# Gated graph aggregation by sorted edges, then slice-token attention over nodes

A Trainium2 kernel in raw Bass, and a series of changes to it. Each change is traced through the code, then its result is given.

The kernel holds 106250 edges in 128 rows of 832 columns and sorts them by the node block they are summed into, in 26 groups of 32 columns. For each group the vector engine builds flags, ranks and one-hot matrices, the tensor engine counts and places entries by matmul in PSUM, the scalar engine copies the runs out, and the pool queue scatters them to the DRAM table `srt`. From group 9 on, the early tiles are summed alongside: `fetch1` gathers gated rows, `select1` builds a selection matrix in one of 18 slots of `S`, `segment1` multiplies the two into bank 6 or 7, and `evac` stores each block's sums. Ordering between engines is by explicit semaphores such as `s_S`, `s_seg`, `s_row` and `s_put`, and `step` makes an engine wait for its own instruction.

## The inputs

The reference program's inputs, by name, type and shape:

~~~text
x: float32 [6250, 256]
src: int32 [106250]
dst: int32 [106250]
edge_weight: float32 [106250]
L0_gnn_W: float32 [256, 256]
L0_gnn_a1: float32 [256, 1]
L0_gnn_a2: float32 [256, 1]
L0_ffn_W_fx: float32 [256, 512]
L0_ffn_b_fx: float32 [512]
L0_ffn_W_x: float32 [256, 512]
L0_ffn_b_x: float32 [512]
L0_ffn_W_slice: float32 [64, 64]
L0_ffn_b_slice: float32 [64]
L0_ffn_W_q: float32 [64, 64]
L0_ffn_W_k: float32 [64, 64]
L0_ffn_W_v: float32 [64, 64]
L0_ffn_W_out: float32 [512, 256]
L0_ffn_b_out: float32 [256]
L0_ffn_temperature: float32 [1, 8, 1, 1]
~~~

## The kernel

This version passes the check below. Parts that the changes do not touch are left out, as marked.

~~~python
import numpy as np
from contextlib import ExitStack
import concourse.bass as bass
from concourse import mybir
F32 = mybir.dt.float32
BF16 = mybir.dt.bfloat16
I32 = mybir.dt.int32
U8 = mybir.dt.uint8
ALU = mybir.AluOpType
ACT = mybir.ActivationFunctionType
AX = mybir.AxisListType
P = 128
N = 6250
F = 256
E = 106250
NB = -(-N // P)
TAIL = N - (NB - 1) * P
ECOL = E // P
EREST = E - ECOL * P
EC = -(-(ECOL + 1) // 32) * 32
T1 = 6
PB1 = T1 * P + P
NT1 = NB * T1
TS = 12
TQ = TS + 1
T = NT1 + NB * TQ
OV = -(-(E // P + NB) // 2) * 2
PB = TQ * P + P
OFF = NB * PB1
LL = OFF + NB * PB + OV * P + (EC - ECOL) * P
SL = 18
RING = SL - 1
CH = 4
GC = 32
HC = GC // 2
RUN = 80
NG = EC // GC
HS = HC + 1
VB = 2 * NB
G1 = 8
STEPS = {2: range(0, 4), 3: range(4, 9), 4: range(9, 14), 5: range(14, 19), 6: range(19, 24), 7: range(24, 25)}
WG = 3
H = 8
G = 64
D = 64
HG = H * G
NP2 = H // 2
GW = F + 1
U = 8
Q = 7
assert NB % Q == 0
EPS = 1e-5
SCALE = float(D) ** -0.5
ds = bass.ds
class Chain:
    def __init__(self, eng, sem):
        self.eng, self.sem, self.n, self.loop, self.per = eng, sem, 0, 0, 0
    def __call__(self, ins):
        ins.then_inc(self.sem, 1)
        self.n += 1
        self.eng.wait_ge(self.sem, self.loop + self.n)
        return self
    def enter(self, i, first, per):
        self.loop = (i - first) * per
    def leave(self, count, per):
        self.loop = 0
        self.n += (count - 1) * per
def build(nc, x, src, dst, ew, W, a1, a2, W_fx, b_fx, W_x, b_x, W_slice, b_slice, W_q, W_k, W_v,
          W_out, b_out, temp, out, gtab, srt, ovs):
    with ExitStack() as ctx:
        def sb(name, shape, dt=F32):
            return ctx.enter_context(nc.sbuf_tensor(name, shape, dt))
        def sem(name):
            return ctx.enter_context(nc.semaphore(name))
        bank = [ctx.enter_context(nc.psum_tensor(f"bank{i}", [P, 512], F32)) for i in range(8)]
# ... lines 76 to 80 left out
        RW = max(SL * GW, 4736)
        SW = max(SL * P, 2308)
# ... lines 83 to 85 left out
        S = S_t[:, 0:SL * P].rearrange("p (u r) -> p u r", r=P)
        class Carve:
            def __init__(self, t, at, end):
                self.t, self.at, self.end = t, at, end
            def __call__(self, n, dt=F32):
                v = self.t[:, self.at:self.at + n]
                self.at += n
                assert self.at <= self.end
                return v if dt == F32 else v.bitcast(dt)
        carve = Carve(big, NB * GW, 4 * NB * P)
        rowi = carve(EC, I32)
        coli = carve(EC, I32)
        packew = carve(2 * EC)
        packf, ewf = packew[:, 0:EC], packew[:, EC:2 * EC]
        hif = carve(EC)
        hib = carve(EC // 2, BF16)
        rankf = carve(EC)
        slotf = carve(EC)
        scan = carve(EC)
        sloti = carve(EC, I32)
        tmpi = carve(EC, I32)
        zeros = carve(LL // P)
        cnt, ntf, ctf, base = carve(NB), carve(NB), carve(NB), carve(NB)
        nti = carve(NB, I32)
        first = carve(NB)
        limit = carve(NB)
# ... lines 112 to 115 left out
        carve = Carve(rows_t, 0, RW)
        mask = carve(EC // 4, U8)
        onesb = carve(EC // 2, BF16)
        lower = carve(P)
        carve = Carve(rows_t, 2048 + 1024, RW)
# ... lines 121 to 130 left out
        iota1 = carve(P)
        ring1 = carve(NT1, I32)
        lof1 = carve(NT1)
        carve = Carve(big, 0, NB * GW)
        hot_s = [carve(HC * RUN).rearrange("p (j s) -> p j s", s=RUN) for k in range(2)]
        hot_v = [carve(HC * VB).rearrange("p (j v b) -> p j v b", v=2, b=NB) for k in range(2)]
        def halved(t, j=HS):
            return t.rearrange("p (b h j) -> p b h j", h=2, j=j)
        flags = [carve(NB * HS, BF16) for k in range(2)]
        flags4 = [halved(t) for t in flags]
        folded = [carve(NB * HC // 2, BF16).rearrange("p (b h j) -> p b h j", h=2, j=HC // 2) for k in range(2)]
        reset = carve(NB * HS, BF16)
        run = carve(NB * HS, BF16)
        run4 = halved(run)
        reset2 = bank[3][:, 0:25 * HS]
        vals2 = bank[4][:, 0:2 * GC].rearrange("p (v j) -> p v j", j=GC)
        rank2 = bank[4][:, 2 * GC:3 * GC]
        buckets = halved(carve(NB * HC, BF16), HC)
        prod = carve(NB * HC, BF16)
        cntp = [carve(2 * NB, BF16).rearrange("p (h v b) -> p h v b", h=2, v=2) for k in range(2)]
        runs = [carve(2 * RUN)[0:VB, :] for k in range(2)]
        neededf = carve(NB)[0:1, :]
        sumf = carve(NB)[0:1, :]
        firstc, firstd = carve(1), carve(1)
        over = carve(1)
        oneb = carve(1, BF16)
        carve = Carve(rows_t, 0, RW)
        offi = carve(OV, I32)
        iota_t = carve(OV)
# ... lines 160 to 210 left out
        RI, ZD, ZA, EX, LG, LD, VA, LV, RS, NW, NM = range(11)
# ... lines 212 to 214 left out
        def col(n):
            return bc[:, n:n + 1]
# ... lines 217 to 229 left out
        def pairs(t, n=P):
            return t.rearrange("p (c n) -> p c n", n=n)
# ... lines 232 to 361 left out
        for i, w in enumerate((W_q, W_k, W_v)):
            late += [(W3[k * G:(k + 1) * G, i, k * G:(k + 1) * G], w) for k in range(2)]
        LAST = NB - 1
        def turn(n):
            return n % SL
        def turns(n):
            return n // SL + 1
        def before(n):
            return n - SL + 1
        def slot(b, u):
            return (b * TS + u) % RING if u < TS else SL - 1
        def filled(b, u):
            return (b * TS + u) // RING + 1 + (NT1 + SL - 1 - slot(b, u)) // SL
        def order(b, u):
            return NT1 + b * TQ + u
        def freed(b, u):
            if u == TS and b:
                return order(b - 1, TS) + 1
            n = b * TS + u - RING
            if u < TS and n >= 0:
                return order(n // TS, n % TS) + 1
            s = slot(b, u)
            return s + ((NT1 - 1 - s) // SL) * SL + 1
        built = [(0, u) for u in range(TQ)] + [(1, u) for u in range(5)]
        for b in range(NB):
            built += [(b + 1, u) for u in range(5, TQ) if b + 1 < NB] + [(b + 2, u) for u in range(5) if b + 2 < NB]
        SEEN = {t: NT1 + i + 1 for i, t in enumerate(built)}
        def blocks(p):
            return [b for b in (2 * p, 2 * p + 1) if b < NB]
        early = {g: (max(0, 16 * (g - G1 - 1)), max(0, 16 * (g - G1))) for g in range(G1, NG)}
        EARLY = early[NG - 1][1]
        LAG, SLAG = 9, 5
        def share(g, late):
            lo, hi = (max(0, n - late) for n in early[g])
            cuts = [lo + (hi - lo) * i // 4 for i in range(5)]
            return [range(cuts[i], cuts[i + 1]) for i in range(4)]
        block = ctx.enter_context(nc.Block())
        @block.sync
        def _(sp):
            sp.wait_ge(s_clear, 1)
            for t, a in ((rowi, src), (coli, dst), (ewf, ew)):
                sp.dma_start(t[:, 0:ECOL], a[0:P * ECOL].rearrange("(p j) -> p j", p=P)).then_inc(s_edge, 16)
                sp.dma_start(t[0:EREST, ECOL:ECOL + 1],
                             a[P * ECOL:E].rearrange("(p j) -> p j", j=1)).then_inc(s_edge, 16)
            sp.wait_ge(s_clear, 3)
            sp.wait_ge(s_zero, 1)
            for k in range(2):
                sp.dma_start(srt[k * LL:k * LL + OFF + NB * PB, :].rearrange("(p t) o -> p (t o)", p=P),
# ... lines 410 to 414 left out
            def store_g(b, k):
                sp.wait_ge(s_gt, b + 1)
                sp.dma_start(gtab[ds(b * P, P), :], Gt[:, k, :]).then_inc(s_gd[k], 16)
# ... lines 418 to 420 left out
            store_g(LAST, 0)
            def half(lo, hi, sem):
                for k in range(2):
                    d = srec[:, k, lo * T1:hi * T1].rearrange("p (b t) -> p b t", t=T1)
                    a = srt[k * LL + lo * PB1:k * LL + hi * PB1, :].rearrange("(b q) o -> b (q o)", q=PB1)
                    sp.dma_start(d, a[:, 0:T1 * P].rearrange("b (p t) -> p b t", t=T1)).then_inc(sem, 16)
            sp.wait_ge(s_run, 32 * G1)
            half(0, CH, s_list[0])
            half(CH, NB, s_list[1])
            sp.wait_ge(s_slow, 1)
            slow = sp.to_reg(sp.value_load(slowi[0:1, 0:1], min_val=0, max_val=1))
            sp.wait_ge(s_run, 32 * NG)
            with sp.If_ne(slow, 0):
                for k in range(2):
# ... lines 435 to 437 left out
                for k in range(2):
                    sp.wait_ge(s_scat[k], 32 * EC // 2)
            def lists(lo, hi, sem):
                for k in range(2):
                    d = srec[:, k, NT1 + lo * TQ:NT1 + hi * TQ].rearrange("p (b t) -> p b t", t=TQ)
# ... lines 443 to 461 left out
            def load_ov(b, k, start=False):
                if not start:
                    sp.wait_ge(s_ev, b - 1)
                sp.dma_start(ovr[:, k, :], ovs[:, ds(b, 1), :].rearrange("p o w -> p (o w)")).then_inc(s_ov[k], 16)
# ... lines 466 to 475 left out
            def store_o(b, k, n=P):
                sp.wait_ge(s_os, b + 1)
                sp.dma_start(out[ds(b * P, n), :], ot[0:n, k, :]).then_inc(s_od[k], 16)
# ... lines 479 to 485 left out
        def _(pool):
# ... lines 487 to 497 left out
            def send(g, h):
# ... lines 499 to 506 left out
                pool.indirect_dma_start(
                    srt[:, :], bass.IndirectOffsetOnAxis(ap=idx[:, k, h:h + 1], axis=0),
                    runs[k][:, h * RUN:(h + 1) * RUN], None).then_inc(s_run, 16)
            def fetch1(lo, hi):
                for n in range(lo, hi):
                    if n == 0 or n == CH * T1:
                        pool.wait_ge(s_idx, 1 if n == 0 else 2)
                        pool.sem_inc(s_tick, 1)
                    if n % WG == 0 and n >= SL:
                        pool.wait_ge(s_seg, before(min(n + WG, NT1) - 1))
                        pool.sem_inc(s_tick, 1)
                    pool.indirect_dma_start(
# ... lines 519 to 576 left out
            def gather(b):
# ... lines 578 to 580 left out
                def tile(u, sem):
                    n = (b % CH) * TQ + u
                    pool.indirect_dma_start(
                        rows[:, slot(b, u), :], None, gtab[:, :],
                        bass.IndirectOffsetOnAxis(ap=ring_i[:, b // CH % 2, n:n + 1], axis=0)).then_inc(sem, 16)
                for u in range(TS):
                    if u % WG == 0:
                        pool.wait_ge(s_seg, max(freed(b, w) for w in range(u, u + WG)))
                        pool.sem_inc(s_tick, 1)
                    tile(u, s_row[slot(b, u)])
# ... lines 591 to 597 left out
        def _(dve):
# ... lines 599 to 601 left out
            v.memset(coli[:, ECOL:EC], 0)
            v.memset(ewf[:, ECOL:EC], 0.0).then_inc(s_clear, 1)
            v.memset(zeros, 0.0).then_inc(s_clear, 1)
            v.memset(res[:, LAST, :], 0.0).then_inc(s_clear, 1)
# ... lines 606 to 630 left out
            step(v.scalar_tensor_tensor(tmpi, coli, 7, tmpi, ALU.logical_shift_left, ALU.bitwise_or))
            v.tensor_copy(packf, tmpi).then_inc(s_pack, 1)
            def flag(g):
                k = g % 2
                if g >= 2:
                    dve.wait_ge(s_base, g - 1)
                step(v.tensor_tensor(flags4[k][:, :, :, 1:HS],
                                     hib[:, g * GC:(g + 1) * GC].rearrange("p (h j) -> p h j", h=2).unsqueeze(1)
                                     .broadcast_to([P, NB, 2, HC]),
                                     buckets, ALU.is_equal))
                v.tensor_tensor(folded[k], flags4[k][:, :, :, 1:HC // 2 + 1], flags4[k][:, :, :, HC // 2 + 1:HS],
                                ALU.add).then_inc(s_flag, 1)
            def values(g, h):
                k = g % 2
                if g:
                    dve.wait_ge(s_put, g * 2 + h - 1)
                for i, t in enumerate((packf, ewf)):
                    w = vals2[:, i, h * HC:(h + 1) * HC] if g > G1 + 1 else t[:, g * GC + h * HC:g * GC + (h + 1) * HC]
                    m = v.tensor_tensor(hot_v[h][:, :, i, :],
                                        flags4[k][:, :, h, 1:HS].rearrange("p b j -> p j b"),
                                        w.unsqueeze(2).broadcast_to([P, HC, NB]), ALU.mult)
                m.then_inc(s_hv, 1)
            def ranks(g):
                k = g % 2
                dve.wait_ge(s_bs, g + 1)
                if g <= G1 + 1:
                    step(v.tensor_tensor_scan(run, reset, flags[k], 0.0, ALU.mult, ALU.add))
                else:
                    for lo in range(0, 2 * NB, 25):
                        n = min(25, 2 * NB - lo) * HS
                        m = v.tensor_tensor_scan(run[:, lo * HS:lo * HS + n], reset2[:, 0:n], flags[k][:, lo * HS:lo * HS + n],
                                                 0.0, ALU.mult, ALU.add)
                    step(m)
            def counts(g):
                k = g % 2
                if g >= 2:
                    dve.wait_ge(s_tot, g)
                for h in range(2):
                    m = v.tensor_tensor(cntp[k][:, h, :, :],
                                        run4[:, :, h, HC:HS].rearrange("p b o -> p o b").broadcast_to([P, 2, NB]),
                                        flags4[k][:, :, h, 0:1].rearrange("p b o -> p o b").broadcast_to([P, 2, NB]),
                                        ALU.subtract)
                m.then_inc(s_cp, 1)
                v.tensor_tensor(halved(prod, HC), run4[:, :, :, 1:HS], flags4[k][:, :, :, 1:HS], ALU.mult).then_inc(s_prod, 1)
            def quad(g):
                at = rank2 if g > G1 + 1 else rankf[:, g * GC:(g + 1) * GC]
                dve.wait_ge(s_quad, g + 1)
                step(v.tensor_reduce(at, bank[1 + 4 * (g % 2)][:, F:F + P].rearrange("p (q j) -> p j q", j=GC), AX.X, ALU.add))
                if g > G1 + 1:
                    v.tensor_copy(rankf[:, g * GC:(g + 1) * GC], rank2)
            def hot(g, h):
                if g:
                    dve.wait_ge(s_put, g * 2 + h - 1)
                r = rank2[:, h * HC:(h + 1) * HC] if g > G1 + 1 else rankf[:, g * GC + h * HC:g * GC + (h + 1) * HC]
                v.tensor_tensor(hot_s[h], r.unsqueeze(2).broadcast_to([P, HC, RUN]),
                                iota1[:, 0:RUN].unsqueeze(1).broadcast_to([P, HC, RUN]), ALU.is_equal).then_inc(s_hs, 1)
            def place(g):
                k = g % 2
                at, most = (firstc, T1 * P) if g < G1 else (firstd, TQ * P)
                dve.wait_ge(s_tot, g + 1)
                if g:
                    dve.wait_ge(s_run, g * 32 - 16)
                v.tensor_scalar(idx[:, k, 1:2], bank[2][0:VB, 1:2], float(most), at[0:VB, :], ALU.min, ALU.add)
                if g == G1 - 1:
                    v.tensor_scalar(part[0:VB, 5:6], bank[2][0:VB, 0:1], float(T1 * P), None, ALU.is_gt)
                    v.tensor_copy(idx[:, 1 - k, 0:1], firstd[0:VB, :]).then_inc(s_idx0, 1)
                else:
                    v.tensor_scalar(idx[:, 1 - k, 0:1], bank[2][0:VB, 0:1], float(most), at[0:VB, :],
                                    ALU.min, ALU.add).then_inc(s_idx0, 1)
            def gate(p):
                bs = blocks(p)
# ... lines 702 to 708 left out
                v.reciprocal(Gt[:, 0:n, F:GW], sm[:, 0:n, 1:2]).then_inc(s_gr, n)
            def steps(g, lo, hi):
                for p in list(STEPS.get(g, ()))[lo:hi]:
                    gate(p)
            flag(0)
# ... lines 714 to 734 left out
            v.tensor_tensor(bxr.rearrange("p (h g) -> p h g", g=G),
                            bank[3][0:3, :].rearrange("p (h g) -> p h g", g=G),
                            bsr[:, :].unsqueeze(1).broadcast_to([3, H, G]), ALU.add).then_inc(s_wxd, 1)
            def bias():
                step(v.tensor_tensor(bxr.rearrange("p (h g) -> p h g", g=G), bxr.rearrange("p (h g) -> p h g", g=G),
                                     tb[0:3, :].unsqueeze(2).broadcast_to([3, H, G]), ALU.mult))
                step(v.tensor_copy(bxh, bxr))
                step(v.tensor_tensor(bxr, bxr, bxh, ALU.subtract))
                step(v.tensor_copy(bxm, bxr))
                step(v.tensor_tensor(bxr, bxr, bxm, ALU.subtract))
                step(v.tensor_scalar(bxf, bxh, pick[:, 0:1], None, ALU.mult))
                step(v.scalar_tensor_tensor(bxf, bxm, pick[:, 1:2], bxf, ALU.mult, ALU.add))
                v.scalar_tensor_tensor(P3[:, :], bxr, pick[:, 2:3], bxf, ALU.mult, ALU.add).then_inc(s_p3, 1)
            def stats(b, view):
                return v.bn_stats(st6[:, ds(b, 1), :].rearrange("p o s -> p (o s)"), view)
# ... lines 750 to 772 left out
            for h in range(2):
                values(1, h)
            quad(1)
            for h in range(2):
                hot(1, h)
            def decode(r, low, ring, rows_, n):
                step(v.tensor_copy(r, rows_))
                step(v.tensor_scalar(n, r, P - 1, None, ALU.bitwise_and))
                v.tensor_copy(low, n)
                v.tensor_scalar(ring, r, 7, None, ALU.logical_shift_right).then_inc(s_idx, 1)
            def decode1(lo, hi, i):
                dve.wait_ge(s_list[i], 32)
                decode(tmpi[:, lo:hi], lof1[:, lo:hi], ring1[:, lo:hi], srec[:, 0, lo:hi], sloti[:, lo:hi])
                dve.wait_ge(s_idx, i + 1)
            def select1(ns):
                for n in ns:
                    if n >= SL:
                        dve.wait_ge(s_seg, before(n))
                    v.tensor_scalar(S[:, turn(n), :], iota[:, :], lof1[:, n:n + 1], srec[:, 1, n:n + 1],
                                    ALU.is_equal, ALU.mult).then_inc(s_S, 1)
            for g in range(2, NG):
                tiles = share(g, SLAG) if g >= G1 else [()] * 4
                if g == G1 + 1:
                    for k in range(2):
                        dve.wait_ge(s_gd[k], 16 * len(range(k, NB, 2)))
                    decode1(0, CH * T1, 0)
                    step(v.tensor_copy(reset2, reset[:, 0:25 * HS]))
                ranks(g)
                steps(g - 1, 2, 3)
                counts(g)
                if g + 1 < NG:
                    flag(g + 1)
                place(g - 1)
                steps(g - 1, 3, 4)
                select1(tiles[0])
                if g > G1 + 1:
                    step(v.tensor_copy(vals2, packew.rearrange("p (v n) -> p v n", v=2)[:, :, g * GC:(g + 1) * GC]))
                values(g, 0)
                steps(g - 1, 4, 5)
                select1(tiles[1])
                values(g, 1)
                steps(g, 0, 1)
                quad(g)
                hot(g, 0)
                select1(tiles[2])
                steps(g, 1, 2)
                hot(g, 1)
                if g == 4:
                    bias()
                if g == G1 + 1:
                    decode1(CH * T1, NT1, 1)
                select1(tiles[3])
            place(NG - 1)
            select1(range(EARLY - SLAG, EARLY + 6))
            step(v.tensor_reduce(part[:, 0:1], rankf, AX.X, ALU.max))
            step(v.tensor_scalar(part[:, 1:2], part[:, 0:1], float(RUN), None, ALU.is_gt))
            step(v.tensor_scalar(part[0:VB, 2:3], bank[2][0:VB, 0:1], float(TQ * P), None, ALU.is_gt))
            step(v.tensor_tensor(part[0:VB, 1:2], part[0:VB, 1:2], part[0:VB, 2:3], ALU.max))
            v.tensor_tensor(part[0:VB, 1:2], part[0:VB, 1:2], part[0:VB, 5:6], ALU.max)
            step(v.memset(part[:, 4:5], 0.0))
            v.tensor_scalar(part[0:NB, 4:5], bank[2][0:NB, 0:1], float(TS * P), None, ALU.is_gt).then_inc(s_long, 1)
            dve.wait_ge(s_longt, 1)
            step(v.tensor_reduce(part[0:1, 3:4], bank[0][0:1, 0:P], AX.X, ALU.max))
            v.tensor_copy(slowi[:, :], part[0:1, 3:4]).then_inc(s_slow, 1)
            v.memset(neededf[:, 0:1], 1.0)
            step(v.tensor_scalar(neededf[:, 1:NB], bank[0][0:1, P + 1:P + NB], part[0:1, 3:4], None, ALU.max))
            v.tensor_copy(neededi[:, 0, :], neededf)
            step(v.tensor_tensor_scan(sumf, ones[0:1, 0:NB], neededf, 0.0, ALU.mult, ALU.add))
            v.tensor_scalar(neededi[:, 1, :], sumf, 16.0, None, ALU.mult).then_inc(s_need, 1)
            dve.wait_ge(s_slow, 1)
            slow = dve.to_reg(dve.value_load(slowi[0:1, 0:1], min_val=0, max_val=1))
            select1(range(EARLY + 6, NT1))
            with dve.If_ne(slow, 0):
                gstep = Chain(dve, s_gen)
                dve.wait_ge(s_run, 32 * NG)
                dve.wait_ge(s_seg, NT1)
                v.tensor_scalar(lower, iota[:, :], iotap[:, 0:1], None, ALU.is_gt)
                v.memset(onesb, 1.0)
                v.memset(accf, 0.0)
                gstep(v.memset(slotf[:, 0:ECOL], 0.0))
                with dve.Fori(0, NB // Q) as i:
                    gstep.enter(i, 0, Q + 1)
                    for q in range(Q):
                        gstep(v.tensor_scalar(scan, hif, iota[:, ds(i * Q + q, 1)], 0.0, ALU.is_equal, ALU.add,
# ... lines 857 to 862 left out
                dve.wait_ge(s_pre, 1)
                gstep(v.tensor_scalar(ntf[:, :], bank[0][:, 64:64 + NB], float(-TQ * P), 0.0, ALU.add, ALU.max))
                gstep(v.tensor_scalar(nti[:, :], ntf[:, :], float(P - 1), None, ALU.add))
                gstep(v.tensor_scalar(nti[:, :], nti[:, :], 7, None, ALU.logical_shift_right))
# ... lines 867 to 872 left out
                gstep(v.tensor_scalar(base[:, :], base[:, :], -1.0, None, ALU.add))
                v.tensor_scalar(novi[:, :], ctf[0:1, NB - 1:NB], 1.0, None, ALU.max).then_inc(s_nov, 1)
                dve.wait_ge(s_nov, 1)
                with dve.Fori(0, NB) as b:
# ... lines 877 to 886 left out
            with dve.If_ne(slow, 0):
# ... lines 888 to 896 left out
                for c in range(2):
                    w = OV // 2
                    v.tensor_scalar(ge[0:1, c * w:(c + 1) * w], bank[1 + c][0:1, 0:w], float(LAST), float(GW),
                                    ALU.min, ALU.mult).then_inc(s_ge, 1)
                dve.wait_ge(s_ge, 4)
                v.tensor_copy(offi[0:1, :], ge[0:1, :]).then_inc(s_off, 1)
# ... lines 903 to 921 left out
            def decode2(c):
                n = min(CH, NB - c * CH) * TQ
                lo = NT1 + c * CH * TQ
                decode(pki[:, 0:n], lof[:, c % 2, 0:n], ring_i[:, c % 2, 0:n], srec[:, 0, lo:lo + n], loi[:, 0:n])
                dve.wait_ge(s_idx, 3 + c)
            def select(b, lo, hi):
                for u in range(lo, hi):
                    n = (b % CH) * TQ + u
                    dve.wait_ge(s_seg, freed(b, u))
                    v.tensor_scalar(S[:, slot(b, u), :], iota[:, :], lof[:, b // CH % 2, n:n + 1],
                                    srec[:, 1, NT1 + b * TQ + u:NT1 + b * TQ + u + 1], ALU.is_equal, ALU.mult).then_inc(s_S, 1)
            def feat(b):
                return res[:, ds(b, 1), :].rearrange("p o f -> p (o f)")
# ... lines 935 to 942 left out
            def heads(t):
                return t.rearrange("p (h g) -> p h g", g=G)
            def largest(b):
                dve.wait_ge(s_lm, b + 1)
                step(v.tensor_reduce(hm[:, 0, :], heads(bank[4][:, :]), AX.X, ALU.max))
            def shift(b):
                if b >= 2:
                    dve.wait_ge(s_M, b - 1)
                v.tensor_tensor(heads(lg[:, b % 2, :]), heads(bank[4][:, :]),
                                hm[:, 0, :].unsqueeze(2).broadcast_to([P, H, G]), ALU.subtract).then_inc(s_ls, 1)
            def weights(b):
                w = heads(lg[:, b % 2, :])
                dve.wait_ge(s_le, b + 1)
                step(v.tensor_reduce(hm[:, 1, :], w, AX.X, ALU.add))
                step(v.reciprocal(hm[:, 2, :], hm[:, 1, :]))
                v.tensor_tensor(w, w, hm[:, 2, :].unsqueeze(2).broadcast_to([P, H, G]), ALU.mult).then_inc(s_sw, 1)
            def gnn(b):
                step(v.reciprocal(col(RI), ag[:, F:GW]))
                step(v.scalar_tensor_tensor(neg[:, :], ag[:, 0:F], col(RI), a1b[:, :], ALU.mult, ALU.mult,
                                            accum_out=col(ZD)))
                v.scalar_tensor_tensor(col(ZA), col(ZD), -1.0, col(ZD), ALU.mult, ALU.min).then_inc(s_z1, 1)
                if b < LAST:
                    select(b + 1, 5, 9)
# ... lines 966 to 968 left out
                dve.wait_ge(s_l1, b * 2 + 2)
                v.scalar_tensor_tensor(col(LD), col(ZD), 0.0, col(LG), ALU.max, ALU.add).then_inc(s_l2, 1)
                dve.wait_ge(s_rel, b + 1)
                step(v.tensor_tensor(pos[:, :], pos[:, :], feat(b), ALU.add))
# ... lines 973 to 1023 left out
            def waitmid():
                mid[0] += 1
                dve.wait_ge(s_mid, mid[0])
# ... lines 1027 to 1029 left out
            def halves(dst, psum, last=None):
                w = psum.rearrange("p (c n) -> p c n", n=P)
                v.tensor_copy(dst[0:G, :, 0:G], w[0:G, :, 0:G])
                return v.tensor_copy(dst[G:P, :, G:P], w[G:P, :, G:P])
# ... lines 1034 to 1059 left out
            def result(b, k, first):
                dve.wait_ge(s_o, b + 1)
                if not first:
                    dve.wait_ge(s_od[k], (b - k) * 8)
                v.tensor_tensor(ot[:, k, :], bank[4 + k][:, 0:F], feat(b), ALU.add).then_inc(s_os, 1)
# ... lines 1065 to 1071 left out
        def _(act):
# ... lines 1073 to 1075 left out
            def guess(n, d, t, v):
                act.wait_ge(s_var, n)
                step(a.activation(t, v, ACT.Ln))
                a.activation(d, t, ACT.Exp, scale=-0.5).then_inc(s_rs0, 1)
            def front(g):
                k = g % 2
                act.wait_ge(s_base, g + 1)
                if g >= 2:
                    act.wait_ge(s_cp, g - 1)
                a.copy(flags4[k][:, :, :, 0], bank[0][:, 0:2 * NB].rearrange("p (b h) -> p b h", h=2)).then_inc(s_bs, 1)
            def runs_out(g):
                k = g % 2
                act.wait_ge(s_put, g * 2 + 2)
                if g >= 2:
                    act.wait_ge(s_run, g * 32 - 32)
                a.copy(runs[k], bank[1 + 4 * k][0:VB, 0:2 * RUN]).then_inc(s_out, 1)
            def xnorm(p):
                for k, b in enumerate(blocks(p)):
                    if p:
                        act.wait_ge(s_xt, b - 1)
                    a.activation(xn1[:, k, :], res[:, b, :], ACT.Identity,
                                 bias=nmr[:, b:b + 1], scale=rstd[:, b:b + 1]).then_inc(s_xn, 1)
            def xtrans(p):
                for k, b in enumerate(blocks(p)):
                    act.wait_ge(s_xt, b + 1)
                    if p:
                        act.wait_ge(s_gm, b - 1)
                    a.copy(xT1[:, k, :], bank[6 + k][:, 0:F]).then_inc(s_xc, 1)
            def gate(p):
                for k, b in enumerate(blocks(p)):
                    act.wait_ge(s_gm, b + 1)
                    if p:
                        act.wait_ge(s_gr, b - 1)
                    a.activation(sm[:, k, 0:1], bank[3 + k][:, F:GW], ACT.Exp, scale=-1.0).then_inc(s_gx, 1)
            def gated(p):
                for k, b in enumerate(blocks(p)):
                    act.wait_ge(s_gr, b + 1)
                    a.activation(Gt[:, k, 0:F], bank[3 + k][:, 0:F], ACT.Identity, bias=zcol[:, 0:1],
                                 scale=Gt[:, k, F:GW]).then_inc(s_gt, 1)
            def evac(ns):
                for n in ns:
                    if n % T1 == T1 - 1:
                        b = n // T1
                        k = b % 2
                        act.wait_ge(s_seg, n + 1)
                        if b >= 2:
                            act.wait_ge(s_pd[k], 16 * (b // 2))
                        a.copy(ovr[:, k, :], bank[6 + k][:, 0:GW]).then_inc(s_evac, 1)
                        act.wait_ge(s_evac, b + 1)
                        act.dma_start(ovs[:, b, :], ovr[:, k, :]).then_inc(s_pd[k], 16)
# ... lines 1126 to 1134 left out
            runs_out(0)
            front(2)
            guess(1, rstd[:, :], lnv[:, :], nwt[:, :])
            act.wait_ge(s_rs, 1)
            last = None
            for g in range(2, G1 + 1):
                todo = list(STEPS.get(g, ()))
                if todo and last is not None:
                    gate(last)
                for i, p in enumerate(todo):
                    if i and last is not None:
                        gate(last)
                    xnorm(p)
                    if i == 0:
                        front(g + 1)
                        runs_out(g - 1)
                    xtrans(p)
                    if last is not None:
                        gated(last)
                    last = p
                if not todo:
                    gate(last)
                    gated(last)
                    front(g + 1)
                    runs_out(g - 1)
            for g in range(G1 + 1, NG):
                runs_out(g - 1)
                for i, ns in enumerate(share(g, LAG)):
                    evac(ns)
                    if i == 0 and g + 1 < NG:
                        front(g + 1)
            runs_out(NG - 1)
            evac(range(EARLY - LAG, NT1))
            def main(b):
                act.wait_ge(s_z1, b + 1)
                a.activation(col(EX), col(ZA), ACT.Exp).then_inc(s_l1, 1)
                act.wait_ge(s_l1, b * 2 + 1)
                a.activation(col(LG), col(EX), ACT.Ln, bias=1.0).then_inc(s_l1, 1)
                if b:
                    act.wait_ge(s_x1, b)
                a.activation(pos[:, :], ag[:, 0:F], ACT.Relu, scale=col(RI)).then_inc(s_rel, 1)
                act.wait_ge(s_l2, b + 1)
                a.activation(neg[:, :], neg[:, :], ACT.Exp, scale=col(LD)).then_inc(s_ex, 1)
                if b:
                    expo(b - 1)
                step.n = 1
                step.loop = b
                guess(b + 2, col(RS), col(LV), col(VA))
                act.wait_ge(s_rs, b + 2)
                if b >= 3:
                    act.wait_ge(s_M, b - 2)
                a.activation(xn[:, b % 3, :], res[:, b, :], ACT.Identity,
                             bias=col(NM), scale=col(RS)).then_inc(s_xn, 1)
                if b >= 2:
                    keep(b - 2)
                act.wait_ge(s_xt, b + NB + 1)
                if b:
                    act.wait_ge(s_lm, b)
                a.copy(xT[:, :], bank[6][:, 0:F]).then_inc(s_xc, 1)
            def expo(b):
                act.wait_ge(s_ls, b + 1)
                a.activation(lg[:, b % 2, :], lg[:, b % 2, :], ACT.Exp).then_inc(s_le, 1)
# ... lines 1197 to 1232 left out
            def load(b, k, first):
                if not first:
                    act.wait_ge(s_o, b - 1)
                a.copy(stg[:, k, :].rearrange("p (c n) -> p c n", n=P), swt[:, :, ds(b * P, P)]).then_inc(s_wl, 1)
# ... lines 1237 to 1243 left out
        def _(pe):
            def mm(o, l, r, start=True, stop=True):
                return nc.tensor.matmul(o, l, r, start=start, stop=stop, skip_group_check=True)
            def above(g):
                k = g % 2
                pe.wait_ge(s_flag, g + 1)
                if g:
                    pe.wait_ge(s_bs, g)
                for j in range(HC // 2):
                    m = mm(bank[0][:, 0:VB], lowerb, folded[k][:, :, :, j], j == 0, j == HC // 2 - 1)
                m.then_inc(s_base, 1)
            def quads(g):
                pe.wait_ge(s_prod, g + 1)
                if g >= 2:
                    pe.wait_ge(s_out, g - 1)
                for n in range(0, NB * GC, P):
                    w = min(P, NB * GC - n)
                    m = mm(bank[1 + 4 * (g % 2)][:, F:F + w], identb, prod[:, n:n + w], n == 0, n + P >= NB * GC)
                m.then_inc(s_quad, 1)
            def put(g, h, lo=0, hi=HC):
                if lo == 0:
                    pe.wait_ge(s_hv, g * 2 + h + 1)
                    pe.wait_ge(s_hs, g * 2 + h + 1)
                for j in range(lo, hi):
                    m = mm(bank[1 + 4 * (g % 2)][0:VB, h * RUN:(h + 1) * RUN], hot_v[h][:, j, :, :].rearrange("p v b -> p (v b)"),
                           hot_s[h][:, j, :], j == 0, j == HC - 1)
                if hi == HC:
                    m.then_inc(s_put, 1)
            def add(lo, hi, k, h, start=False):
                return mm(bank[2][0:VB, lo:hi], cntp[k][:, h, :, :].rearrange("p v b -> p (v b)"),
                          oneb[:, lo:hi], start, False)
            def total(g):
                k = g % 2
                fresh = g in (0, G1)
                pe.wait_ge(s_cp, g + 1)
                if g:
                    pe.wait_ge(s_idx0, g + 1)
                if not fresh:
                    add(1, 2, 1 - k, 1)
                add(0, 2, k, 0, fresh)
                add(0, 1, k, 1).then_inc(s_tot, 1)
            def transposes(n, src, ps):
                pe.wait_ge(s_xn, n + 1)
                for c in range(2):
                    t = nc.tensor.transpose(ps[:, c * P:(c + 1) * P], src[:, c * P:(c + 1) * P], ident[:, :])
                t.then_inc(s_xt, 1)
            def xtrans(p):
                for k, b in enumerate(blocks(p)):
                    if p:
                        pe.wait_ge(s_xc, b - 1)
                    transposes(b, xn1[:, k, :], bank[6 + k])
            def support(p):
                for k, b in enumerate(blocks(p)):
                    pe.wait_ge(s_xc, b + 1)
                    if p:
                        pe.wait_ge(s_gt, b - 1)
                    mm(bank[3 + k][:, 0:GW], xT1[:, k, 0:P], Wg[:, 0, :], True, False)
                    mm(bank[3 + k][:, 0:GW], xT1[:, k, P:F], Wg[:, 1, :], False, True).then_inc(s_gm, 1)
            def segment1(ns):
                for n in ns:
                    b, u = divmod(n, T1)
                    pe.wait_ge(s_row[turn(n)], 16 * turns(n))
                    pe.wait_ge(s_S, n + 1)
                    if u == 0 and b >= 2:
                        pe.wait_ge(s_evac, b - 1)
                    mm(bank[6 + b % 2][:, 0:GW], S[:, turn(n), :], rows[:, turn(n), :], u == 0, u == T1 - 1).then_inc(s_seg, 1)
# ... lines 1310 to 1330 left out
            total(1)
            put(1, 0)
            put(1, 1)
            for g in range(2, G1):
                todo = list(STEPS.get(g, ())) + [None] * 5
                def first(i):
                    if todo[i] is not None:
                        xtrans(todo[i])
                def second(i):
                    if todo[i] is not None:
                        support(todo[i])
                above(g + 1)
                first(0)
                quads(g)
                total(g)
                second(0)
                put(g, 0, 0, HC // 2)
                first(1)
                put(g, 0, HC // 2, HC)
                second(1)
                put(g, 1, 0, HC // 2)
                first(2)
                put(g, 1, HC // 2, HC)
                second(2)
                for i in (3, 4):
                    first(i)
                    second(i)
            for g in range(G1, NG):
                tiles = share(g, LAG)
                segment1(tiles[0])
                quads(g)
                total(g)
                if g + 1 < NG:
                    above(g + 1)
                segment1(tiles[1])
                put(g, 0)
                segment1(tiles[2])
                put(g, 1)
                segment1(tiles[3])
            segment1(range(EARLY - LAG, EARLY + 6))
            pe.wait_ge(s_long, 1)
            nc.tensor.transpose(bank[0][0:1, 0:P], part[:, 1:2], ident[:, :])
            nc.tensor.transpose(bank[0][0:1, P:2 * P], part[:, 4:5], ident[:, :]).then_inc(s_longt, 1)
            segment1(range(EARLY + 6, NT1))
            pe.wait_ge(s_slow, 1)
            slow = pe.to_reg(pe.value_load(slowi[0:1, 0:1], min_val=0, max_val=1))
            with pe.If_ne(slow, 0):
                pe.wait_ge(s_cnt, 1)
                mm(bank[0][:, 0:NB], lower, cnt[:, :])
                mm(bank[0][:, 64:64 + NB], ones[:, :], cnt[:, :]).then_inc(s_pre, 1)
                pe.wait_ge(s_nov, 1)
                nov = pe.value_load(novi[0:1, 0:1], min_val=1, max_val=OV)
# ... lines 1383 to 1395 left out
            pe.wait_ge(s_need, 1)
            pe.wait_ge(s_out, NG)
            pe.wait_ge(s_evac, NB)
            pe.wait_ge(s_p3, 1)
            pe.wait_ge(s_ovd, 1)
            for c in (2, 3):
                mm(bank[c][:, :], zrow[0:1, 0:P], Wxs[0:1, 0, :], True, False)
            def segment(b, lo, hi):
                for u in range(lo, hi):
                    if u < TS:
# ... lines 1406 to 1446 left out
            def waitmic(n=1, act=0):
                mic[0] += n
                pe.wait_ge(s_mic, mic[0])
                if act:
                    ma[0] += act
                    pe.wait_ge(s_ma, ma[0])
            pe.wait_ge(s_wc, NB)
            pe.wait_ge(s_w3, 16 * len(late))
            waitmic(1, 1)
            for c in range(NP2):
# ... lines 1457 to 1504 left out
_INS = ['x', 'src', 'dst', 'edge_weight', 'L0_gnn_W', 'L0_gnn_a1', 'L0_gnn_a2', 'L0_ffn_W_fx', 'L0_ffn_b_fx',
        'L0_ffn_W_x', 'L0_ffn_b_x', 'L0_ffn_W_slice', 'L0_ffn_b_slice', 'L0_ffn_W_q', 'L0_ffn_W_k', 'L0_ffn_W_v',
        'L0_ffn_W_out', 'L0_ffn_b_out', 'L0_ffn_temperature']
def kernel(**inputs):
# ... lines 1509 to 1514 left out
    for name in _INS:
        a = _np.ascontiguousarray(inputs[name])
        arrays[f"in_{name}_dram"] = a
        args.append(nc.dram_tensor(f"in_{name}_dram", a.shape, _mybir.dt.from_np(a.dtype), kind="ExternalInput").ap())
    out = nc.dram_tensor("out_0_dram", (N, F), F32, kind="ExternalOutput").ap()
    gtab = nc.dram_tensor("gated_rows_dram", (NB * P, GW), F32, kind="Internal").ap()
    srt = nc.dram_tensor("sorted_edges_dram", (2 * LL, 1), F32, kind="Internal").ap()
    ovs = nc.dram_tensor("overflow_sums_dram", (P, NB, GW), F32, kind="Internal").ap()
# ... lines 1523 to 1526 left out
~~~

## The check

Each version is built for the chip and then run in the instruction-level simulator with its race detector on. The run must end, and the outputs must be finite and agree with the reference within bounds. A version can fail by a data race (a PSUM bank conflict among them), a semaphore race, a deadlock, NaN or inf, wrong values, a read of memory that it has not written, or a refusal by the build. The simulator fills memory that was never written with NaN and refuses most reads of bytes that still belong to an earlier tile.

## Change 1, to the kernel above

~~~diff
--- before.py
+++ after.py
@@ -673,11 +673,9 @@
                 m.then_inc(s_cp, 1)
                 v.tensor_tensor(halved(prod, HC), run4[:, :, :, 1:HS], flags4[k][:, :, :, 1:HS], ALU.mult).then_inc(s_prod, 1)
             def quad(g):
-                at = rank2 if g > G1 + 1 else rankf[:, g * GC:(g + 1) * GC]
                 dve.wait_ge(s_quad, g + 1)
-                step(v.tensor_reduce(at, bank[1 + 4 * (g % 2)][:, F:F + P].rearrange("p (q j) -> p j q", j=GC), AX.X, ALU.add))
-                if g > G1 + 1:
-                    v.tensor_copy(rankf[:, g * GC:(g + 1) * GC], rank2)
+                step(v.tensor_reduce(rankf[:, g * GC:(g + 1) * GC],
+                                     bank[1 + 4 * (g % 2)][:, F:F + P].rearrange("p (q j) -> p j q", j=GC), AX.X, ALU.add))
             def hot(g, h):
                 if g:
                     dve.wait_ge(s_put, g * 2 + h - 1)
~~~

The change makes `quad` reduce straight into the group's slice of `rankf` for every group, and removes its write to `rank2` and the copy from `rank2` to `rankf`. Two things are to be checked: whether the `rankf` slice is complete before each later instruction that reads it, and whether the ranks that `hot` reads for `g > G1 + 1` are those of group `g`.

`quad` wraps its `v.tensor_reduce` in `step(...)`, which raises a semaphore and waits for it before the vector queue goes on, as `Chain.__call__` shows. Each group fills its own 32 of the 832 columns, and `step(v.tensor_reduce(part[:, 0:1], rankf, AX.X, ALU.max))` comes after the loop. The `rankf` slices are complete for it.

`hot` still takes `rank2[:, h * HC:(h + 1) * HC] if g > G1 + 1`, and `G1 + 1` is 9. `rank2` is `bank[4]`, columns 64 to 95, and `at = rank2` was its only source of ranks. The last printed write there is `support`'s matmul into `bank[3 + k][:, 0:GW]` with `k` equal to 1. Groups 10 to 25 therefore compare feature products with `iota1`, `hot_s` comes out zero, and 16 of 26 groups enter the lists with weight 0.

If every node had the average 17 edges, spread at random over the groups, (16/26)^17 of 6250 nodes is about 1.6 nodes with no weighted edge, and uneven counts make it more. Their sum is 0, and `step(v.reciprocal(col(RI), ag[:, F:GW]))` puts infinity into `bc`.

Verdict: it produces NaN or inf.

Result: the version produced NaN or inf.

~~~text
NonfiniteError: bc has 2 nonfinite elements, 1.5625%
~~~

## Change 2, to the kernel above

~~~diff
--- before.py
+++ after.py
@@ -645,22 +645,15 @@
                 if g:
                     dve.wait_ge(s_put, g * 2 + h - 1)
                 for i, t in enumerate((packf, ewf)):
-                    w = vals2[:, i, h * HC:(h + 1) * HC] if g > G1 + 1 else t[:, g * GC + h * HC:g * GC + (h + 1) * HC]
                     m = v.tensor_tensor(hot_v[h][:, :, i, :],
                                         flags4[k][:, :, h, 1:HS].rearrange("p b j -> p j b"),
-                                        w.unsqueeze(2).broadcast_to([P, HC, NB]), ALU.mult)
+                                        t[:, g * GC + h * HC:g * GC + (h + 1) * HC].unsqueeze(2).broadcast_to([P, HC, NB]),
+                                        ALU.mult)
                 m.then_inc(s_hv, 1)
             def ranks(g):
                 k = g % 2
                 dve.wait_ge(s_bs, g + 1)
-                if g <= G1 + 1:
-                    step(v.tensor_tensor_scan(run, reset, flags[k], 0.0, ALU.mult, ALU.add))
-                else:
-                    for lo in range(0, 2 * NB, 25):
-                        n = min(25, 2 * NB - lo) * HS
-                        m = v.tensor_tensor_scan(run[:, lo * HS:lo * HS + n], reset2[:, 0:n], flags[k][:, lo * HS:lo * HS + n],
-                                                 0.0, ALU.mult, ALU.add)
-                    step(m)
+                step(v.tensor_tensor_scan(run, reset, flags[k], 0.0, ALU.mult, ALU.add))
             def counts(g):
                 k = g % 2
                 if g >= 2:
~~~

The change makes `values` read `packf` and `ewf` directly for every group, and makes `ranks` run one scan over `run`, `reset` and `flags[k]` instead of pieces that use `reset2`. Two things are to be checked: whether `reset` still holds its original contents at every `ranks` call, and whether the `packf` and `ewf` slices hold the same values that `vals2` supplied for group `g`.

`reset` is carved from `big` between `folded` and `run`, and `Carve` advances `at` by each size, so it shares no column with `flags`, `run` or `prod`. The printed lines of the group loop that name it, `ranks` and the copy into `reset2`, only read it. The kept scan covers 49 * 2 * 17 = 1666 columns and is the very instruction that groups up to 9 take. Later groups had the same columns in pieces of 25, 25, 25 and 23 runs of 17. `step` now waits for the whole scan before `counts` reads `run`. The contents hold at every call.

`packew` has `packf` as its first 832 columns and `ewf` as its second. `vals2[:, i, h * HC:(h + 1) * HC]` was an fp32 copy of columns `g * GC + h * HC` onward of half `i`, which is the slice now read. That copy still stands ahead of `values(g, 0)` in the queue and read the same data there. The wait on `s_put` before `hot_v` is overwritten, and the single `s_hv` increment, are unchanged.

Verdict: it passes the check.

Result: the version passed the check.

## Change 3, to the kernel above

~~~diff
--- before.py
+++ after.py
@@ -673,16 +673,14 @@
                 m.then_inc(s_cp, 1)
                 v.tensor_tensor(halved(prod, HC), run4[:, :, :, 1:HS], flags4[k][:, :, :, 1:HS], ALU.mult).then_inc(s_prod, 1)
             def quad(g):
-                at = rank2 if g > G1 + 1 else rankf[:, g * GC:(g + 1) * GC]
                 dve.wait_ge(s_quad, g + 1)
-                step(v.tensor_reduce(at, bank[1 + 4 * (g % 2)][:, F:F + P].rearrange("p (q j) -> p j q", j=GC), AX.X, ALU.add))
-                if g > G1 + 1:
-                    v.tensor_copy(rankf[:, g * GC:(g + 1) * GC], rank2)
+                step(v.tensor_reduce(rankf[:, g * GC:(g + 1) * GC],
+                                     bank[1 + 4 * (g % 2)][:, F:F + P].rearrange("p (q j) -> p j q", j=GC), AX.X, ALU.add))
             def hot(g, h):
                 if g:
                     dve.wait_ge(s_put, g * 2 + h - 1)
-                r = rank2[:, h * HC:(h + 1) * HC] if g > G1 + 1 else rankf[:, g * GC + h * HC:g * GC + (h + 1) * HC]
-                v.tensor_tensor(hot_s[h], r.unsqueeze(2).broadcast_to([P, HC, RUN]),
+                v.tensor_tensor(hot_s[h],
+                                rankf[:, g * GC + h * HC:g * GC + (h + 1) * HC].unsqueeze(2).broadcast_to([P, HC, RUN]),
                                 iota1[:, 0:RUN].unsqueeze(1).broadcast_to([P, HC, RUN]), ALU.is_equal).then_inc(s_hs, 1)
             def place(g):
                 k = g % 2
~~~

The change makes `quad` reduce into `rankf` and `hot` read its ranks from `rankf` for every group, so that neither uses `rank2`. Two things are to be checked: whether the `rankf` slice that `hot` reads is the one `quad` has finished writing for that group, and whether the reduction of `rankf` into `part` still sees every group's ranks.

`quad(g)` waits for `s_quad` to reach `g + 1`, reduces four partial sums per column from `bank[1 + 4 * (g % 2)][:, F:F + P]`, and is wrapped in `step`, which holds the vector queue until the write is done. `hot(g, 0)` and `hot(g, 1)` follow it in the same queue. They read columns `g * 32` to `g * 32 + 15` and the next 16, exactly the 32 columns written. Other groups write other columns, so the slice is finished and stays intact.

`hot` now has two SBUF inputs, `rankf` and `iota1`. The Trainium skill's VectorE page names inputs that start in different quadrants as a hang hazard; both start at partition 0 here.

The final reduction reads all of `rankf`, 26 groups of 32 columns, or 832. Groups up to 9 already wrote their slices directly. Groups 10 to 25 now do so too, where an unstepped copy from `rank2` did it. Both buffers are F32, so each value is the same, and every reduction into `rankf` has been waited for before `part` is computed.

Verdict: it passes the check.

Result: the version passed the check.

## Change 4, on top of change 2

~~~diff
--- before.py
+++ after.py
@@ -95,8 +95,8 @@
         carve = Carve(big, NB * GW, 4 * NB * P)
         rowi = carve(EC, I32)
         coli = carve(EC, I32)
-        packew = carve(2 * EC)
-        packf, ewf = packew[:, 0:EC], packew[:, EC:2 * EC]
+        ewf = carve(EC)
+        packf = carve(EC)
         hif = carve(EC)
         hib = carve(EC // 2, BF16)
         rankf = carve(EC)
@@ -142,9 +142,6 @@
         reset = carve(NB * HS, BF16)
         run = carve(NB * HS, BF16)
         run4 = halved(run)
-        reset2 = bank[3][:, 0:25 * HS]
-        vals2 = bank[4][:, 0:2 * GC].rearrange("p (v j) -> p v j", j=GC)
-        rank2 = bank[4][:, 2 * GC:3 * GC]
         buckets = halved(carve(NB * HC, BF16), HC)
         prod = carve(NB * HC, BF16)
         cntp = [carve(2 * NB, BF16).rearrange("p (h v b) -> p h v b", h=2, v=2) for k in range(2)]
@@ -390,11 +387,10 @@
             return [b for b in (2 * p, 2 * p + 1) if b < NB]
         early = {g: (max(0, 16 * (g - G1 - 1)), max(0, 16 * (g - G1))) for g in range(G1, NG)}
         EARLY = early[NG - 1][1]
-        LAG, SLAG = 9, 5
-        def share(g, late):
-            lo, hi = (max(0, n - late) for n in early[g])
-            cuts = [lo + (hi - lo) * i // 4 for i in range(5)]
-            return [range(cuts[i], cuts[i + 1]) for i in range(4)]
+        def share(g):
+            lo, hi = early[g]
+            cuts = [lo, lo + (hi - lo) // 4, lo + (hi - lo) * 5 // 8, hi]
+            return [range(cuts[i], cuts[i + 1]) for i in range(3)]
         block = ctx.enter_context(nc.Block())
         @block.sync
         def _(sp):
@@ -666,16 +662,14 @@
                 m.then_inc(s_cp, 1)
                 v.tensor_tensor(halved(prod, HC), run4[:, :, :, 1:HS], flags4[k][:, :, :, 1:HS], ALU.mult).then_inc(s_prod, 1)
             def quad(g):
-                at = rank2 if g > G1 + 1 else rankf[:, g * GC:(g + 1) * GC]
                 dve.wait_ge(s_quad, g + 1)
-                step(v.tensor_reduce(at, bank[1 + 4 * (g % 2)][:, F:F + P].rearrange("p (q j) -> p j q", j=GC), AX.X, ALU.add))
-                if g > G1 + 1:
-                    v.tensor_copy(rankf[:, g * GC:(g + 1) * GC], rank2)
+                step(v.tensor_reduce(rankf[:, g * GC:(g + 1) * GC],
+                                     bank[1 + 4 * (g % 2)][:, F:F + P].rearrange("p (q j) -> p j q", j=GC), AX.X, ALU.add))
             def hot(g, h):
                 if g:
                     dve.wait_ge(s_put, g * 2 + h - 1)
-                r = rank2[:, h * HC:(h + 1) * HC] if g > G1 + 1 else rankf[:, g * GC + h * HC:g * GC + (h + 1) * HC]
-                v.tensor_tensor(hot_s[h], r.unsqueeze(2).broadcast_to([P, HC, RUN]),
+                v.tensor_tensor(hot_s[h],
+                                rankf[:, g * GC + h * HC:g * GC + (h + 1) * HC].unsqueeze(2).broadcast_to([P, HC, RUN]),
                                 iota1[:, 0:RUN].unsqueeze(1).broadcast_to([P, HC, RUN]), ALU.is_equal).then_inc(s_hs, 1)
             def place(g):
                 k = g % 2
@@ -784,12 +778,11 @@
                     v.tensor_scalar(S[:, turn(n), :], iota[:, :], lof1[:, n:n + 1], srec[:, 1, n:n + 1],
                                     ALU.is_equal, ALU.mult).then_inc(s_S, 1)
             for g in range(2, NG):
-                tiles = share(g, SLAG) if g >= G1 else [()] * 4
+                tiles = share(g) if g >= G1 else [()] * 3
                 if g == G1 + 1:
                     for k in range(2):
                         dve.wait_ge(s_gd[k], 16 * len(range(k, NB, 2)))
                     decode1(0, CH * T1, 0)
-                    step(v.tensor_copy(reset2, reset[:, 0:25 * HS]))
                 ranks(g)
                 steps(g - 1, 2, 3)
                 counts(g)
@@ -798,12 +791,10 @@
                 place(g - 1)
                 steps(g - 1, 3, 4)
                 select1(tiles[0])
-                if g > G1 + 1:
-                    step(v.tensor_copy(vals2, packew.rearrange("p (v n) -> p v n", v=2)[:, :, g * GC:(g + 1) * GC]))
                 values(g, 0)
                 steps(g - 1, 4, 5)
+                values(g, 1)
                 select1(tiles[1])
-                values(g, 1)
                 steps(g, 0, 1)
                 quad(g)
                 hot(g, 0)
@@ -814,9 +805,9 @@
                     bias()
                 if g == G1 + 1:
                     decode1(CH * T1, NT1, 1)
-                select1(tiles[3])
+                select1(tiles[2])
             place(NG - 1)
-            select1(range(EARLY - SLAG, EARLY + 6))
+            select1(range(EARLY, EARLY + 6))
             step(v.tensor_reduce(part[:, 0:1], rankf, AX.X, ALU.max))
             step(v.tensor_scalar(part[:, 1:2], part[:, 0:1], float(RUN), None, ALU.is_gt))
             step(v.tensor_scalar(part[0:VB, 2:3], bank[2][0:VB, 0:1], float(TQ * P), None, ALU.is_gt))
@@ -1151,13 +1142,13 @@
                     front(g + 1)
                     runs_out(g - 1)
             for g in range(G1 + 1, NG):
+                if g + 1 < NG:
+                    front(g + 1)
                 runs_out(g - 1)
-                for i, ns in enumerate(share(g, LAG)):
+                for ns in share(g):
                     evac(ns)
-                    if i == 0 and g + 1 < NG:
-                        front(g + 1)
             runs_out(NG - 1)
-            evac(range(EARLY - LAG, NT1))
+            evac(range(EARLY, NT1))
             def main(b):
                 act.wait_ge(s_z1, b + 1)
                 a.activation(col(EX), col(ZA), ACT.Exp).then_inc(s_l1, 1)
@@ -1349,18 +1340,17 @@
                     first(i)
                     second(i)
             for g in range(G1, NG):
-                tiles = share(g, LAG)
+                tiles = share(g)
+                if g + 1 < NG:
+                    above(g + 1)
                 segment1(tiles[0])
                 quads(g)
                 total(g)
-                if g + 1 < NG:
-                    above(g + 1)
                 segment1(tiles[1])
                 put(g, 0)
+                put(g, 1)
                 segment1(tiles[2])
-                put(g, 1)
-                segment1(tiles[3])
-            segment1(range(EARLY - LAG, EARLY + 6))
+            segment1(range(EARLY, EARLY + 6))
             pe.wait_ge(s_long, 1)
             nc.tensor.transpose(bank[0][0:1, 0:P], part[:, 1:2], ident[:, :])
             nc.tensor.transpose(bank[0][0:1, P:2 * P], part[:, 4:5], ident[:, :]).then_inc(s_longt, 1)
~~~

The change drops the PSUM copies `reset2`, `vals2` and `rank2`, carves `ewf` and `packf` separately, and reschedules the early tiles with a three-range `share` without lags. Two things are to be checked: whether the reordered `front`, `runs_out`, `above`, `segment1` and `evac` waits can all be met, and whether `select1` handles each tile once and in order, so that `s_S` counts match `segment1`.

`above(g + 1)` now opens the tensor queue's trip, ahead of its `segment1` calls, and `front(g + 1)` opens the scalar queue's trip. `front(g + 1)` needs `s_base` at `g + 2`, which `above(g + 1)` raises, and `runs_out(g - 1)` needs `put` of the previous trip. `evac` follows both, so these moved waits form no circle with each other.

`share(9)` has cuts 0, 4, 10, 16, so `tiles[2]` is tiles 10 to 15. The diff turns the trip's last call into `select1(tiles[2])` and leaves the `select1(tiles[2])` after `hot(g, 0)`. Trip 9 thus writes slots 10 to 15 twice. The first pass takes `s_S` from 10 to 16. The second writes slot 10 again after `hot(g, 1)`, without an `s_seg` wait because `n` is below 18.

`segment1` reads slot 10 once `s_S` reaches 11, met by the first pass; `put(g, 1)` ahead of it waits for nothing later on the vector queue than `hot(g, 1)`. Nothing orders this read against the second write. `s_S` also ends six ahead, so trip 10 could read slot 16 before `select1` writes tile 16 there, but trip 9 comes first.

Verdict: it fails with a data race.

Result: the version failed with a data race.

~~~text
RaceCondition: Single-core race (core 0)
READ(S) without proper synchronization with prior op WRITE(S) which is DVE instruction #336, but this READ is only synchronized with DVE instructions through #331.
Prior Instruction I-5787 : DVE TensorScalarPtr wait:S[s_idx]>=2 out=[dt.float32@S_set+1280:[[2308, 128], [1, 128]]] in=[dt.float32@iota_set:[[128, 128], [1, 128]], dt.float32@lg_set+624:[[1024, 128], [1, 1]], dt.float32@srec_set+941:[[1862, 128], [1, 1]]] op0=AluOpType.is_equal reverse0=False op1=AluOpType.mult reverse1=False apply_transpose=False is_tensor_scalar_addr=False is_scalar_tensor_tensor=False is_tensor_tensor_scan=False negate_second_output=False  update:S[s_S]++1
[cut]
~~~

## Change 5, on top of change 2

This one passes the check and is taken as given; later changes start from it.

~~~diff
--- before.py
+++ after.py
@@ -95,8 +95,8 @@
         carve = Carve(big, NB * GW, 4 * NB * P)
         rowi = carve(EC, I32)
         coli = carve(EC, I32)
-        packew = carve(2 * EC)
-        packf, ewf = packew[:, 0:EC], packew[:, EC:2 * EC]
+        ewf = carve(EC)
+        packf = carve(EC)
         hif = carve(EC)
         hib = carve(EC // 2, BF16)
         rankf = carve(EC)
@@ -142,9 +142,6 @@
         reset = carve(NB * HS, BF16)
         run = carve(NB * HS, BF16)
         run4 = halved(run)
-        reset2 = bank[3][:, 0:25 * HS]
-        vals2 = bank[4][:, 0:2 * GC].rearrange("p (v j) -> p v j", j=GC)
-        rank2 = bank[4][:, 2 * GC:3 * GC]
         buckets = halved(carve(NB * HC, BF16), HC)
         prod = carve(NB * HC, BF16)
         cntp = [carve(2 * NB, BF16).rearrange("p (h v b) -> p h v b", h=2, v=2) for k in range(2)]
@@ -390,11 +387,10 @@
             return [b for b in (2 * p, 2 * p + 1) if b < NB]
         early = {g: (max(0, 16 * (g - G1 - 1)), max(0, 16 * (g - G1))) for g in range(G1, NG)}
         EARLY = early[NG - 1][1]
-        LAG, SLAG = 9, 5
-        def share(g, late):
-            lo, hi = (max(0, n - late) for n in early[g])
-            cuts = [lo + (hi - lo) * i // 4 for i in range(5)]
-            return [range(cuts[i], cuts[i + 1]) for i in range(4)]
+        def share(g):
+            lo, hi = early[g]
+            cuts = [lo, lo + (hi - lo) // 4, lo + (hi - lo) * 5 // 8, hi]
+            return [range(cuts[i], cuts[i + 1]) for i in range(3)]
         block = ctx.enter_context(nc.Block())
         @block.sync
         def _(sp):
@@ -666,16 +662,14 @@
                 m.then_inc(s_cp, 1)
                 v.tensor_tensor(halved(prod, HC), run4[:, :, :, 1:HS], flags4[k][:, :, :, 1:HS], ALU.mult).then_inc(s_prod, 1)
             def quad(g):
-                at = rank2 if g > G1 + 1 else rankf[:, g * GC:(g + 1) * GC]
                 dve.wait_ge(s_quad, g + 1)
-                step(v.tensor_reduce(at, bank[1 + 4 * (g % 2)][:, F:F + P].rearrange("p (q j) -> p j q", j=GC), AX.X, ALU.add))
-                if g > G1 + 1:
-                    v.tensor_copy(rankf[:, g * GC:(g + 1) * GC], rank2)
+                step(v.tensor_reduce(rankf[:, g * GC:(g + 1) * GC],
+                                     bank[1 + 4 * (g % 2)][:, F:F + P].rearrange("p (q j) -> p j q", j=GC), AX.X, ALU.add))
             def hot(g, h):
                 if g:
                     dve.wait_ge(s_put, g * 2 + h - 1)
-                r = rank2[:, h * HC:(h + 1) * HC] if g > G1 + 1 else rankf[:, g * GC + h * HC:g * GC + (h + 1) * HC]
-                v.tensor_tensor(hot_s[h], r.unsqueeze(2).broadcast_to([P, HC, RUN]),
+                v.tensor_tensor(hot_s[h],
+                                rankf[:, g * GC + h * HC:g * GC + (h + 1) * HC].unsqueeze(2).broadcast_to([P, HC, RUN]),
                                 iota1[:, 0:RUN].unsqueeze(1).broadcast_to([P, HC, RUN]), ALU.is_equal).then_inc(s_hs, 1)
             def place(g):
                 k = g % 2
@@ -784,12 +778,11 @@
                     v.tensor_scalar(S[:, turn(n), :], iota[:, :], lof1[:, n:n + 1], srec[:, 1, n:n + 1],
                                     ALU.is_equal, ALU.mult).then_inc(s_S, 1)
             for g in range(2, NG):
-                tiles = share(g, SLAG) if g >= G1 else [()] * 4
+                tiles = share(g) if g >= G1 else [()] * 3
                 if g == G1 + 1:
                     for k in range(2):
                         dve.wait_ge(s_gd[k], 16 * len(range(k, NB, 2)))
                     decode1(0, CH * T1, 0)
-                    step(v.tensor_copy(reset2, reset[:, 0:25 * HS]))
                 ranks(g)
                 steps(g - 1, 2, 3)
                 counts(g)
@@ -798,25 +791,22 @@
                 place(g - 1)
                 steps(g - 1, 3, 4)
                 select1(tiles[0])
-                if g > G1 + 1:
-                    step(v.tensor_copy(vals2, packew.rearrange("p (v n) -> p v n", v=2)[:, :, g * GC:(g + 1) * GC]))
                 values(g, 0)
                 steps(g - 1, 4, 5)
+                values(g, 1)
                 select1(tiles[1])
-                values(g, 1)
                 steps(g, 0, 1)
                 quad(g)
                 hot(g, 0)
-                select1(tiles[2])
                 steps(g, 1, 2)
                 hot(g, 1)
                 if g == 4:
                     bias()
                 if g == G1 + 1:
                     decode1(CH * T1, NT1, 1)
-                select1(tiles[3])
+                select1(tiles[2])
             place(NG - 1)
-            select1(range(EARLY - SLAG, EARLY + 6))
+            select1(range(EARLY, EARLY + 6))
             step(v.tensor_reduce(part[:, 0:1], rankf, AX.X, ALU.max))
             step(v.tensor_scalar(part[:, 1:2], part[:, 0:1], float(RUN), None, ALU.is_gt))
             step(v.tensor_scalar(part[0:VB, 2:3], bank[2][0:VB, 0:1], float(TQ * P), None, ALU.is_gt))
@@ -1151,13 +1141,13 @@
                     front(g + 1)
                     runs_out(g - 1)
             for g in range(G1 + 1, NG):
+                if g + 1 < NG:
+                    front(g + 1)
                 runs_out(g - 1)
-                for i, ns in enumerate(share(g, LAG)):
+                for ns in share(g):
                     evac(ns)
-                    if i == 0 and g + 1 < NG:
-                        front(g + 1)
             runs_out(NG - 1)
-            evac(range(EARLY - LAG, NT1))
+            evac(range(EARLY, NT1))
             def main(b):
                 act.wait_ge(s_z1, b + 1)
                 a.activation(col(EX), col(ZA), ACT.Exp).then_inc(s_l1, 1)
@@ -1349,18 +1339,17 @@
                     first(i)
                     second(i)
             for g in range(G1, NG):
-                tiles = share(g, LAG)
+                tiles = share(g)
+                if g + 1 < NG:
+                    above(g + 1)
                 segment1(tiles[0])
                 quads(g)
                 total(g)
-                if g + 1 < NG:
-                    above(g + 1)
                 segment1(tiles[1])
                 put(g, 0)
+                put(g, 1)
                 segment1(tiles[2])
-                put(g, 1)
-                segment1(tiles[3])
-            segment1(range(EARLY - LAG, EARLY + 6))
+            segment1(range(EARLY, EARLY + 6))
             pe.wait_ge(s_long, 1)
             nc.tensor.transpose(bank[0][0:1, 0:P], part[:, 1:2], ident[:, :])
             nc.tensor.transpose(bank[0][0:1, P:2 * P], part[:, 4:5], ident[:, :]).then_inc(s_longt, 1)
~~~

## Change 6, on top of change 5

~~~diff
--- before.py
+++ after.py
@@ -95,8 +95,8 @@
         carve = Carve(big, NB * GW, 4 * NB * P)
         rowi = carve(EC, I32)
         coli = carve(EC, I32)
-        ewf = carve(EC)
-        packf = carve(EC)
+        packew = carve(2 * EC)
+        packf, ewf = packew[:, 0:EC], packew[:, EC:2 * EC]
         hif = carve(EC)
         hib = carve(EC // 2, BF16)
         rankf = carve(EC)
~~~

The change carves one buffer `packew` of `2 * EC` columns and makes `packf` its first half and `ewf` its second, in place of two separate carves in the other order. Two things are to be checked: whether every access to `packf` and `ewf` stays inside its own half, and whether the buffers carved after them keep their offsets and fit the carve's end.

`EC` is 832, so `packew` spans 1664 columns, with `packf` on 0 to 831 and `ewf` on 832 to 1663. The loads into `ewf` touch its columns 0 to 829 and, on ten partitions, column 830; the memset touches 830 and 831. `v.tensor_copy(packf, tmpi)` fills exactly 832 columns. `values` reads `t[:, g * GC + h * HC:g * GC + (h + 1) * HC]`, whose largest end is 25 * 32 + 32 = 832. Each of these accesses is sliced from its own name, so none crosses into the other half.

`Carve` starts at `NB * GW` = 12593, and `rowi` and `coli` bring it to 14257. One carve of 1664 columns ends at 15921, where two carves of 832 ended, so `hif` and every later buffer keep their offsets. The carves printed from `rowi` to `limit` sum to 10990 columns, with `zeros` taking 1911 of them. They end at 23583, below the limit `4 * NB * P` = 25088. Both halves remain F32 at whole-column offsets, so every start stays 4-byte aligned.

Verdict: it passes the check.

Result: the version passed the check.

## Change 7, on top of change 5

~~~diff
--- before.py
+++ after.py
@@ -824,7 +824,7 @@
             v.tensor_scalar(neededi[:, 1, :], sumf, 16.0, None, ALU.mult).then_inc(s_need, 1)
             dve.wait_ge(s_slow, 1)
             slow = dve.to_reg(dve.value_load(slowi[0:1, 0:1], min_val=0, max_val=1))
-            select1(range(EARLY + 6, NT1))
+            select1(range(EARLY, NT1))
             with dve.If_ne(slow, 0):
                 gstep = Chain(dve, s_gen)
                 dve.wait_ge(s_run, 32 * NG)
~~~

The change starts the `select1` range that follows the load of `slow` on the vector engine at `EARLY` instead of `EARLY + 6`. Two things are to be checked: whether `s_S` reaches `n + 1` only once `S[:, turn(n), :]` holds tile `n`, and whether no `select1` write to `S` can meet a `segment1` matmul that is reading the same slot.

`EARLY` is 272. The group loop selects tiles 0 to 271 and `select1(range(EARLY, EARLY + 6))` selects 272 to 277, which leaves `s_S` at 278. The changed range starts at 272 again, so six repeats write slots 2 to 7 and raise `s_S` to 284. On the tensor queue `segment1(range(EARLY + 6, NT1))` starts with tile 278 and waits for `s_S` at 279. The repeat of tile 272 meets that wait, while slot `turn(278)`, which is 8, still holds tile 260.

The repeated writes themselves are ordered. The matmuls of tiles 272 to 277 stand ahead of the transpose that raises `s_longt`, which the vector queue has waited for, and the Trainium skill's TensorE page says matmuls complete in program order.

The new write of tile 278 is not. `select1` makes it wait for `s_seg` at `before(278)`, which covers the matmuls up to tile 260 and not that of tile 278. The matmul of tile 278 reads slot 8 with nothing between it and that write, and on a chip it could use tile 260's matrix.

Verdict: it fails with a data race.

Result: the version failed with a data race.

~~~text
RaceCondition: Single-core race (core 0)
WRITE(S) without proper synchronization with prior op READ(S) which is PE instruction #1951, but this WRITE is only synchronized with PE instructions through #1950.
Prior Instruction I-15935 :  PE Matmult wait:S[s_S]>=279 out=[dt.float32@bank6_set:[[512, 128], [1, 257]]] in=[dt.float32@rows_set+2056:[[4736, 128], [1, 257]], dt.float32@S_set+1024:[[2308, 128], [1, 128]]] start_tensor_calc=False stop_tensor_calc=False tile_size=(128, 128) tile_position=(0, 0)  update:S[s_seg]++1
[cut]
~~~
